# A change to a kernel

A Trainium2 kernel in raw Bass. Each change is traced through the code before it is run; then its result is given, and at the end why.

## The reference

~~~python
import numpy as np
import jax
import jax.numpy as jnp
def _softmax(x, axis=-1):
    return jax.nn.softmax(x, axis=axis)
def _gelu(x):
    return jax.nn.gelu(x, approximate=True)
def _silu(x):
    return jax.nn.silu(x)
def _sigmoid(x):
    return jax.nn.sigmoid(x)
def _layernorm(x, axis=-1, eps=1e-05):
    m = jnp.mean(x, axis=axis, keepdims=True)
    v = jnp.var(x, axis=axis, keepdims=True)
    return (x - m) / jnp.sqrt(v + eps)
def _scatter_add(tgt, idx, src, axis=0):
    return tgt.at[idx].add(src)
def _segment_sum(src, seg, n):
    return jax.ops.segment_sum(src, seg, n)
kernel_name = 'mk_adj_resnorm_d1_adj_r2_49085e'
def setup_inputs(seed: int=0):
    np.random.seed(seed)
    _w = jnp.asarray
    def _rec_inputs():
        import jax
        import jax.numpy as jnp
        _gk = jax.random.key(seed)
        x = -0.0006008 + 1.001 * jax.random.normal(jax.random.fold_in(_gk, 1), (8192, 128), jnp.float32)
        _a = jax.random.bernoulli(jax.random.fold_in(_gk, 2), 0.000976562, (8192, 8192))
        _a = jnp.logical_or(_a, jnp.eye(8192, dtype=bool))
        _af = _a.astype(jnp.float32)
        _af = _af * jax.random.uniform(jax.random.fold_in(_gk, 3), (8192, 8192), jnp.float32, 0.05, 1)
        adj = _af
        return (x, adj)
    x, adj = _rec_inputs()
    def _L0_gnn_setup():
        import jax, jax.numpy as jnp
        import numpy as np
        N = 5000
        F = 128
        key = jax.random.key(seed)
        k1, k2 = jax.random.split(key)
        x = jax.random.normal(k1, (N, F), dtype=jnp.float32)
        A = jax.random.uniform(k2, (N, N), dtype=jnp.float32)
        W = jnp.ones((F,), dtype=jnp.float32)
        return {'input': x, 'A': A, 'W': W}
    _L0_gnn_all = _L0_gnn_setup()
    _L0_gnn_in = {k: v for k, v in _L0_gnn_all.items() if k in ('W',)}
    del _L0_gnn_all
    return {'x': x, 'adj': adj, 'L0_gnn_W': _L0_gnn_in['W']}
def reference(x, adj, L0_gnn_W):
    import jax
    import jax.numpy as jnp
    def _L0_gnn_ref(input, A, W):
        import jax, jax.numpy as jnp
        import numpy as np
        N = 5000
        F = 128
        hidden = input * W
        return A @ hidden
    x = _layernorm(x + _L0_gnn_ref(x, adj, L0_gnn_W), axis=-1)
    return x
_drawn_inputs = setup_inputs
def setup_inputs(seed=0):
    import zlib
    import numpy as np
    out = dict(_drawn_inputs(seed))
    spreads = {'L0_gnn_W': (1.0, 0.2)}
    factors = {}
    for name, (base, spread) in spreads.items():
        noise = np.random.default_rng([zlib.crc32(name.encode()), seed]).standard_normal(out[name].shape)
        drawn = base * np.exp(spread * noise) if base else spread * noise
        out[name] = jnp.asarray(drawn.astype(out[name].dtype))
    for name, factor in factors.items():
        out[name] = (out[name] * factor).astype(out[name].dtype)
    return out
~~~

## The kernel

This version passes the check below.

~~~python
from contextlib import ExitStack
import concourse.bass as bass
from concourse import mybir
F32 = mybir.dt.float32
F32R = mybir.dt.float32r
ALU = mybir.AluOpType
ACT = mybir.ActivationFunctionType
P = 128
ROWS = 512
CHUNKS = 4
EPS = 1e-5
LINE = 2048
RAW = 6
HI = 3
LO = 3
XSEMS = 4
BANKS = 6
FIRST = 4
FINE = 3
APART = 12
LAST = 3
COPY_AFTER = 2
TURN_AFTER = 2
STATS_AFTER = 4
ROOT_AFTER = 6
NORM_AFTER = 7
STORE_AFTER = 16
def resnorm_program(nc, x, adj, w, ident, out):
    _, NC, F = x.shape
    TILES = adj.shape[0]
    TPG = NC // CHUNKS
    GROUPS = TILES // TPG
    BLOCKS = ROWS // P
    assert F == P and FINE <= min(FIRST, RAW) and GROUPS * ROWS == NC * P
    def tile_at(t):
        if t < FIRST * TPG:
            return t % FIRST, t // FIRST
        return t // TPG, t % TPG
    def last_tile(g):
        return FIRST * (TPG - 1) + g if g < FIRST else (g + 1) * TPG - 1
    def epilogue_from(g):
        if g == 0:
            return last_tile(FIRST - 1)
        return max(last_tile(g), epilogue_from(g - 1) + APART)
    def epilogue_of(t, after):
        return [g for g in range(GROUPS - 1) if epilogue_from(g) + after == t]
    def steps(t):
        if t < FINE:
            return [(slice(c, c + 1), t * CHUNKS + c + 1) for c in range(CHUNKS)]
        return [(slice(0, CHUNKS), made(t))]
    def made(t):
        return (t + 1) * CHUNKS if t < FINE else FINE * CHUNKS + t - FINE + 1
    WHOLE = [(g, 0, BLOCKS) for g in range(GROUPS - 1)]
    HALVES = [(GROUPS - 1, 0, BLOCKS // 2), (GROUPS - 1, BLOCKS // 2, BLOCKS)]
    def unit(g, b0):
        return g + (1 if b0 else 0)
    def last_bank(h):
        return (GROUPS + h) % BANKS
    with ExitStack() as ctx:
        def sb(name, shape, dt=F32, align=LINE):
            return ctx.enter_context(nc.sbuf_tensor(name, shape, dt, align_bytes=align))
        def sem(name):
            return ctx.enter_context(nc.semaphore(name))
        x_sb = sb("x_sb", [P, NC, F])
        x_hi = sb("x_hi", [P, NC, F], F32R)
        x_lo = sb("x_lo", [P, NC, F], F32R)
        raw = sb("raw", [P, RAW, CHUNKS, ROWS])
        a_hi = sb("a_hi", [P, HI, CHUNKS, ROWS], F32R)
        a_lo = sb("a_lo", [P, LO, CHUNKS, ROWS], F32R)
        yT = sb("yT", [P, ROWS])
        z = sb("z", [P, BLOCKS, F])
        o_sb = sb("o_sb", [P, BLOCKS, F])
        ident_sb = sb("ident_sb", [P, P])
        w_sb = sb("w_sb", [P, 1], align=32)
        stats = sb("stats", [P, BLOCKS, 6], align=32)
        moments = sb("moments", [P, BLOCKS, 2], align=32)
        neg_half = sb("neg_half", [P, BLOCKS], align=32)
        root = sb("root", [P, BLOCKS], align=32)
        rstd0 = sb("rstd0", [P, BLOCKS], align=32)
        newton = sb("newton", [P, BLOCKS], align=32)
        rstd = sb("rstd", [P, BLOCKS], align=32)
        eps = sb("eps", [P, 1], align=32)
        sums = ctx.enter_context(nc.psum_tensor("sums", [P, BANKS, ROWS], F32))
        turned = ctx.enter_context(nc.psum_tensor("turned", [P, BLOCKS, F], F32))
        consts_loaded = sem("consts_loaded")
        x_loaded = [sem(f"x_loaded{i}") for i in range(XSEMS)]
        first_loaded = [[sem(f"first_loaded{t}_{c}") for c in range(CHUNKS)] for t in range(FINE)]
        tile_loaded = [sem(f"tile_loaded{s}") for s in range(RAW)]
        x_hi_made = sem("x_hi_made")
        x_lo_made = sem("x_lo_made")
        hi_made = sem("hi_made")
        lo_made = sem("lo_made")
        tile_used = sem("tile_used")
        sums_copied = sem("sums_copied")
        sums_turned = sem("sums_turned")
        eps_made = sem("eps_made")
        half_summed = sem("half_summed")
        half_joined = sem("half_joined")
        z_made = sem("z_made")
        stats_made = sem("stats_made")
        moments_made = sem("moments_made")
        neg_half_made = sem("neg_half_made")
        root_made = sem("root_made")
        rstd0_made = sem("rstd0_made")
        newton_made = sem("newton_made")
        rstd_made = sem("rstd_made")
        rows_made = sem("rows_made")
        rows_stored = sem("rows_stored")
        CONSTS = 2 * 16
        def tile_landed(t):
            return 16 * (t // RAW + (0 if t % RAW < FINE else 1))
        block = ctx.enter_context(nc.Block())
        @block.sync
        def _(sp):
            def load_x(k):
                if k >= XSEMS:
                    sp.wait_ge(x_hi_made, k - XSEMS + 1)
                cs = slice(k * CHUNKS, (k + 1) * CHUNKS)
                sp.dma_start(x_sb[:, cs], x[:, cs]).then_inc(x_loaded[k % XSEMS], 16)
            def load(t):
                g, k = tile_at(t)
                if t >= RAW:
                    sp.wait_ge(lo_made, made(t - RAW))
                if t < FINE:
                    for c in range(CHUNKS):
                        sp.dma_start(raw[:, t, c], adj[g * TPG + k, :, c]).then_inc(first_loaded[t][c], 16)
                else:
                    sp.dma_start(raw[:, t % RAW], adj[g * TPG + k]).then_inc(tile_loaded[t % RAW], 16)
            def store(g, b0, b1):
                sp.wait_ge(rows_made, g * BLOCKS + b1)
                sp.dma_start(out[g, :, b0:b1], o_sb[:, b0:b1]).then_inc(rows_stored, 16)
            for t in range(TILES):
                g, k = tile_at(t)
                if g == 0:
                    load_x(k)
                load(t)
                if t == 2 * FIRST:
                    sp.dma_start(w_sb[:, :], w).then_inc(consts_loaded, 16)
                    sp.dma_start(ident_sb[:, :], ident).then_inc(consts_loaded, 16)
                for done in epilogue_of(t, STORE_AFTER):
                    store(*WHOLE[done])
            for done in range(GROUPS - 1):
                if epilogue_from(done) + STORE_AFTER >= TILES:
                    store(*WHOLE[done])
            for half in HALVES:
                store(*half)
            sp.wait_ge(rows_stored, 16 * (GROUPS + 1))
        @block.scalar
        def _(act):
            def split_x(k):
                cs = slice(k * CHUNKS, (k + 1) * CHUNKS)
                act.wait_ge(x_loaded[k % XSEMS], 16 * (k // XSEMS + 1))
                act.activation(x_hi[:, cs], x_sb[:, cs], ACT.Copy).then_inc(x_hi_made, 1)
            def split_tile(t):
                if t >= HI:
                    act.wait_ge(tile_used, t - HI + 1)
                for chunks, _ in steps(t):
                    if t < FINE:
                        act.wait_ge(first_loaded[t][chunks.start], 16)
                    else:
                        act.wait_ge(tile_loaded[t % RAW], tile_landed(t))
                    act.activation(a_hi[:, t % HI, chunks], raw[:, t % RAW, chunks], ACT.Copy)\
                       .then_inc(hi_made, 1)
            def copy_sums(g):
                act.wait_ge(tile_used, last_tile(g) + 1 if g < GROUPS - 1 else TILES - LAST)
                if g:
                    act.wait_ge(sums_turned, g)
                else:
                    act.wait_ge(consts_loaded, CONSTS)
                act.activation(yT[:, :], sums[:, g % BANKS], ACT.Copy, scale=w_sb[:, 0:1])\
                   .then_inc(sums_copied, 1)
            def take_root(g, b0, b1):
                act.wait_ge(moments_made, g * BLOCKS + b1)
                if g and b0 == 0:
                    act.wait_ge(rstd_made, g)
                act.activation(root[:, b0:b1], moments[:, b0:b1, 1], ACT.Sqrt, bias=eps[:, 0:1])\
                   .then_inc(root_made, 1)
            act.wait_ge(eps_made, 1)
            act.activation(root[0:1, 0:1], nc.const_aps.tensor(1.0, (1, 1), F32), ACT.Sqrt)
            for t in range(TILES):
                g, k = tile_at(t)
                if g == 0:
                    split_x(k)
                split_tile(t)
                for done in epilogue_of(t, COPY_AFTER):
                    copy_sums(done)
                for done in epilogue_of(t, ROOT_AFTER):
                    take_root(*WHOLE[done])
            copy_sums(GROUPS - 1)
            for half in HALVES:
                take_root(*half)
        @block.gpsimd
        def _(pool):
            for k in range(TPG):
                cs = slice(k * CHUNKS, (k + 1) * CHUNKS)
                pool.wait_ge(x_hi_made, k + 1)
                pool.tensor_tensor(x_lo[:, cs], x_sb[:, cs], x_hi[:, cs].bitcast(F32),
                                   ALU.subtract).then_inc(x_lo_made, 1)
        @block.vector
        def _(vec):
            def split_tile(t):
                if t >= LO:
                    vec.wait_ge(tile_used, t - LO + 1)
                for chunks, count in steps(t):
                    vec.wait_ge(hi_made, count)
                    vec.tensor_tensor(a_lo[:, t % LO, chunks], raw[:, t % RAW, chunks],
                                      a_hi[:, t % HI, chunks].bitcast(F32), ALU.subtract).then_inc(lo_made, 1)
            def join(g, b0, b1):
                h = unit(0, b0)
                vec.wait_ge(half_summed, h + 1)
                vec.wait_ge(sums_copied, GROUPS)
                vec.scalar_tensor_tensor(out=yT[:, b0 * P:b1 * P], in0=sums[:, last_bank(h), b0 * P:b1 * P],
                                         scalar=w_sb[:, 0:1], in1=yT[:, b0 * P:b1 * P],
                                         op0=ALU.mult, op1=ALU.add).then_inc(half_joined, 1)
            def residual(g, b0, b1):
                vec.wait_ge(sums_turned, unit(g, b0) + 1)
                vec.tensor_tensor(z[:, b0:b1], turned[:, b0:b1], x_sb[:, g * BLOCKS + b0:g * BLOCKS + b1],
                                  ALU.add).then_inc(z_made, 1)
                vec.wait_ge(z_made, unit(g, b0) + 1)
            def statistics(b0, b1):
                for b in range(b0, b1):
                    vec.bn_stats(stats[:, b], z[:, b]).then_inc(stats_made, 1)
            def variance(g, b0, b1):
                for b in range(b0, b1):
                    vec.wait_ge(stats_made, g * BLOCKS + b + 1)
                    vec.bn_aggr(moments[:, b], stats[:, b]).then_inc(moments_made, 1)
                vec.wait_ge(moments_made, g * BLOCKS + b1)
                vec.tensor_scalar(neg_half[:, b0:b1], moments[:, b0:b1, 1], -0.5, -0.5 * EPS,
                                  ALU.mult, ALU.add).then_inc(neg_half_made, 1)
            def refine(g, b0, b1):
                u = unit(g, b0)
                vec.wait_ge(root_made, u + 1)
                vec.reciprocal(rstd0[:, b0:b1], root[:, b0:b1]).then_inc(rstd0_made, 1)
                vec.wait_ge(rstd0_made, u + 1)
                vec.wait_ge(neg_half_made, u + 1)
                vec.tensor_tensor(newton[:, b0:b1], neg_half[:, b0:b1], rstd0[:, b0:b1], ALU.mult)\
                   .then_inc(newton_made, 1)
                vec.wait_ge(newton_made, 2 * u + 1)
                vec.tensor_tensor(newton[:, b0:b1], newton[:, b0:b1], rstd0[:, b0:b1], ALU.mult)\
                   .then_inc(newton_made, 1)
                vec.wait_ge(newton_made, 2 * u + 2)
                vec.scalar_tensor_tensor(out=rstd[:, b0:b1], in0=newton[:, b0:b1], scalar=1.5,
                                         in1=rstd0[:, b0:b1], op0=ALU.add, op1=ALU.mult)\
                   .then_inc(rstd_made, 1)
            def rows(g, b0, b1):
                vec.wait_ge(rstd_made, unit(g, b0) + 1)
                if g:
                    vec.wait_ge(rows_stored, 16 * g)
                for b in range(b0, b1):
                    vec.tensor_scalar(o_sb[:, b], z[:, b], moments[:, b, 0:1], rstd[:, b:b + 1],
                                      ALU.subtract, ALU.mult).then_inc(rows_made, 1)
            vec.memset(eps[:, :], EPS).then_inc(eps_made, 1)
            for t in range(TILES):
                split_tile(t)
                for done in epilogue_of(t, STATS_AFTER):
                    residual(*WHOLE[done])
                    statistics(0, BLOCKS // 2)
                for done in epilogue_of(t, STATS_AFTER + 1):
                    statistics(BLOCKS // 2, BLOCKS)
                    variance(*WHOLE[done])
                for done in epilogue_of(t, NORM_AFTER):
                    refine(*WHOLE[done])
                for done in epilogue_of(t, NORM_AFTER + 1):
                    rows(*WHOLE[done])
            first, second = HALVES
            join(*first)
            residual(*first)
            statistics(*first[1:])
            variance(*first)
            refine(*first)
            rows(*first)
            join(*second)
            residual(*second)
            statistics(*second[1:])
            variance(*second)
            refine(*second)
            rows(*second)
        @block.tensor
        def _(pe):
            def products(t):
                g, k = tile_at(t)
                bank = g % BANKS
                final = last_tile(g) if g < GROUPS - 1 else TILES - LAST - 1
                if g == 0:
                    pe.wait_ge(x_hi_made, k + 1)
                if k == 0 and g >= BANKS:
                    pe.wait_ge(sums_copied, g - BANKS + 1)
                def high(chunks):
                    for c in range(chunks.start, chunks.stop):
                        pe.matmul(sums[:, bank], x_hi[:, k * CHUNKS + c], a_hi[:, t % HI, c],
                                  start=(k == 0 and c == 0), stop=False)
                def low(chunks):
                    for c in range(chunks.start, chunks.stop):
                        mm = pe.matmul(sums[:, bank], x_hi[:, k * CHUNKS + c], a_lo[:, t % LO, c],
                                       start=False, stop=(t == final and c == CHUNKS - 1))
                    return mm
                def rest_of_x():
                    if g == 0:
                        pe.wait_ge(x_lo_made, k + 1)
                    for c in range(CHUNKS):
                        mm = pe.matmul(sums[:, bank], x_lo[:, k * CHUNKS + c], a_hi[:, t % HI, c],
                                       start=False, stop=False)
                    return mm
                if t < FINE:
                    for chunks, count in steps(t):
                        pe.wait_ge(hi_made, count)
                        high(chunks)
                        pe.wait_ge(lo_made, count)
                        low(chunks)
                    mm = rest_of_x()
                else:
                    pe.wait_ge(hi_made, made(t))
                    high(slice(0, CHUNKS))
                    rest_of_x()
                    pe.wait_ge(lo_made, made(t))
                    mm = low(slice(0, CHUNKS))
                mm.then_inc(tile_used, 1)
            def last_products(t, b0, b1, between=None):
                _, k = tile_at(t)
                rows = slice(b0 * P, b1 * P)
                bank = last_bank(unit(0, b0))
                pe.wait_ge(hi_made, made(t))
                for c in range(CHUNKS):
                    pe.matmul(sums[:, bank, rows], x_hi[:, k * CHUNKS + c], a_hi[:, t % HI, c, rows],
                              start=(t == TILES - LAST and c == 0), stop=False)
                for c in range(CHUNKS):
                    pe.matmul(sums[:, bank, rows], x_lo[:, k * CHUNKS + c], a_hi[:, t % HI, c, rows],
                              start=False, stop=False)
                if between:
                    turn(*between)
                pe.wait_ge(lo_made, made(t))
                for c in range(CHUNKS):
                    mm = pe.matmul(sums[:, bank, rows], x_hi[:, k * CHUNKS + c], a_lo[:, t % LO, c, rows],
                                   start=False, stop=(t == TILES - 1 and c == CHUNKS - 1))
                return mm
            def turn(g, b0, b1):
                if g < GROUPS - 1:
                    pe.wait_ge(sums_copied, g + 1)
                else:
                    pe.wait_ge(half_joined, unit(0, b0) + 1)
                if g == 0:
                    pe.wait_ge(consts_loaded, CONSTS)
                elif b0 == 0:
                    pe.wait_ge(z_made, g)
                for b in range(b0, b1):
                    mm = pe.transpose(turned[:, b], yT[:, b * P:(b + 1) * P], ident_sb[:, :])
                mm.then_inc(sums_turned, 1)
            for t in range(TILES - LAST):
                products(t)
                for done in epilogue_of(t, TURN_AFTER):
                    turn(*WHOLE[done])
            first, second = HALVES
            for t in range(TILES - LAST, TILES):
                mm = last_products(t, *first[1:])
            mm.then_inc(half_summed, 1)
            for t in range(TILES - LAST, TILES):
                mm = last_products(t, *second[1:], between=first if t == TILES - LAST else None)
            mm.then_inc(half_summed, 1)
            turn(*second)
def kernel(x, adj, L0_gnn_W):
    import numpy as np
    import concourse.bacc as bacc
    from concourse.bass_utils import run_bass_kernel_spmd
    n, f = x.shape
    groups, chunks = n // ROWS, n // P
    arrays = {
        "x_l": np.ascontiguousarray(np.asarray(x).reshape(chunks, P, f).transpose(1, 0, 2)),
        "adj_l": np.ascontiguousarray(
            np.asarray(adj).reshape(groups, ROWS, chunks // CHUNKS, CHUNKS, P).transpose(0, 2, 4, 3, 1)
        ).reshape(groups * chunks // CHUNKS, P, CHUNKS, ROWS),
        "w_l": np.asarray(L0_gnn_W).reshape(f, 1),
        "ident_l": np.eye(P, dtype=np.float32),
    }
    nc = bacc.Bacc("TRN2", target_bir_lowering=False, num_devices=1)
    aps = [nc.dram_tensor(name, a.shape, F32, kind="ExternalInput").ap() for name, a in arrays.items()]
    out = nc.dram_tensor("out_l", [groups, P, ROWS // P, f], F32, kind="ExternalOutput").ap()
    resnorm_program(nc, *aps, out)
    r = run_bass_kernel_spmd(nc, [arrays], core_ids=[0])
    return r.results[0]["out_l"].transpose(0, 2, 1, 3).reshape(n, f)
~~~

## The check

Each version is built for the chip and then run in the instruction-level simulator with its race detector on. The run must end, and the outputs must be finite and agree with the reference within bounds. A version can fail by a data race, a semaphore race, a deadlock, NaN or inf, wrong values, a read of memory that it has not written, or a refusal by the build. The simulator fills memory that was never written with NaN and refuses most reads of bytes that still belong to an earlier tile.

## Change 1, to the kernel above

~~~diff
--- before.py
+++ after.py
@@ -14,10 +14,12 @@
 HI = 3
 LO = 3
 XSEMS = 4
-BANKS = 6
-FIRST = 4
-FINE = 3
-APART = 12
+BANKS = 7
+FIRST = 6
+FINE = 4
+HALVED = 8
+APART = 10
+WARM = (9, 3, 5)
 LAST = 3
 COPY_AFTER = 2
 TURN_AFTER = 2
@@ -25,17 +27,18 @@
 ROOT_AFTER = 6
 NORM_AFTER = 7
 STORE_AFTER = 16
-def resnorm_program(nc, x, adj, w, ident, out):
-    _, NC, F = x.shape
-    TILES = adj.shape[0]
-    TPG = NC // CHUNKS
+def tile_at(t, tpg):
+    if t < FIRST * tpg:
+        return t % FIRST, t // FIRST
+    return t // tpg, t % tpg
+def resnorm_program(nc, x, head, adj, w, ident, out):
+    _, TPG, F = x.shape
+    F //= CHUNKS
+    TILES = FINE + adj.shape[0]
     GROUPS = TILES // TPG
     BLOCKS = ROWS // P
-    assert F == P and FINE <= min(FIRST, RAW) and GROUPS * ROWS == NC * P
-    def tile_at(t):
-        if t < FIRST * TPG:
-            return t % FIRST, t // FIRST
-        return t // TPG, t % TPG
+    assert F == P and GROUPS == TPG and CHUNKS * F == ROWS
+    assert FINE <= min(FIRST, RAW) and FINE + HALVED == 2 * RAW and FIRST < BANKS
     def last_tile(g):
         return FIRST * (TPG - 1) + g if g < FIRST else (g + 1) * TPG - 1
     def epilogue_from(g):
@@ -44,12 +47,12 @@
         return max(last_tile(g), epilogue_from(g - 1) + APART)
     def epilogue_of(t, after):
         return [g for g in range(GROUPS - 1) if epilogue_from(g) + after == t]
-    def steps(t):
-        if t < FINE:
-            return [(slice(c, c + 1), t * CHUNKS + c + 1) for c in range(CHUNKS)]
-        return [(slice(0, CHUNKS), made(t))]
-    def made(t):
-        return (t + 1) * CHUNKS if t < FINE else FINE * CHUNKS + t - FINE + 1
+    def pieces(t):
+        n = CHUNKS if t < FINE else 2 if t < FINE + HALVED else 1
+        return [slice(i * CHUNKS // n, (i + 1) * CHUNKS // n) for i in range(n)]
+    def made(t, i=None):
+        before = sum(len(pieces(u)) for u in range(min(t, FINE + HALVED))) + max(t - FINE - HALVED, 0)
+        return before + (len(pieces(t)) if i is None else i + 1)
     WHOLE = [(g, 0, BLOCKS) for g in range(GROUPS - 1)]
     HALVES = [(GROUPS - 1, 0, BLOCKS // 2), (GROUPS - 1, BLOCKS // 2, BLOCKS)]
     def unit(g, b0):
@@ -61,14 +64,14 @@
             return ctx.enter_context(nc.sbuf_tensor(name, shape, dt, align_bytes=align))
         def sem(name):
             return ctx.enter_context(nc.semaphore(name))
-        x_sb = sb("x_sb", [P, NC, F])
-        x_hi = sb("x_hi", [P, NC, F], F32R)
-        x_lo = sb("x_lo", [P, NC, F], F32R)
+        x_sb = sb("x_sb", [P, TPG, CHUNKS * F])
+        x_hi = sb("x_hi", [P, TPG, CHUNKS * F], F32R)
+        x_lo = sb("x_lo", [P, TPG, CHUNKS * F], F32R)
         raw = sb("raw", [P, RAW, CHUNKS, ROWS])
         a_hi = sb("a_hi", [P, HI, CHUNKS, ROWS], F32R)
         a_lo = sb("a_lo", [P, LO, CHUNKS, ROWS], F32R)
         yT = sb("yT", [P, ROWS])
-        z = sb("z", [P, BLOCKS, F])
+        z = sb("z", [P, BLOCKS * F])
         o_sb = sb("o_sb", [P, BLOCKS, F])
         ident_sb = sb("ident_sb", [P, P])
         w_sb = sb("w_sb", [P, 1], align=32)
@@ -81,11 +84,14 @@
         rstd = sb("rstd", [P, BLOCKS], align=32)
         eps = sb("eps", [P, 1], align=32)
         sums = ctx.enter_context(nc.psum_tensor("sums", [P, BANKS, ROWS], F32))
-        turned = ctx.enter_context(nc.psum_tensor("turned", [P, BLOCKS, F], F32))
+        turned = ctx.enter_context(nc.psum_tensor("turned", [P, BLOCKS * F], F32))
         consts_loaded = sem("consts_loaded")
         x_loaded = [sem(f"x_loaded{i}") for i in range(XSEMS)]
         first_loaded = [[sem(f"first_loaded{t}_{c}") for c in range(CHUNKS)] for t in range(FINE)]
+        half_loaded = [[sem(f"half_loaded{s}_{h}") for h in range(2)] for s in range(RAW)]
         tile_loaded = [sem(f"tile_loaded{s}") for s in range(RAW)]
+        first_x_loaded = sem("first_x_loaded")
+        zeros_made = sem("zeros_made")
         x_hi_made = sem("x_hi_made")
         x_lo_made = sem("x_lo_made")
         hi_made = sem("hi_made")
@@ -107,30 +113,43 @@
         rows_made = sem("rows_made")
         rows_stored = sem("rows_stored")
         CONSTS = 2 * 16
-        def tile_landed(t):
-            return 16 * (t // RAW + (0 if t % RAW < FINE else 1))
+        def piece_landed(t, i):
+            if t < FINE:
+                return first_loaded[t][i], 16
+            if t < FINE + HALVED:
+                return half_loaded[t % RAW][i], 16 * (1 if t < FINE + RAW else 2)
+            return tile_loaded[t % RAW], 16 * (t // RAW - 1)
+        def hi_of(t, chunks):
+            if t < TILES - 2:
+                return a_hi[:, t % HI, chunks]
+            return (x_lo if t == TILES - 1 else x_hi)[:, 0:CHUNKS][:, chunks]
+        def lo_of(t, chunks):
+            if t < TILES - 1:
+                return a_lo[:, t % LO, chunks]
+            return x_lo[:, CHUNKS:2 * CHUNKS][:, chunks]
         block = ctx.enter_context(nc.Block())
         @block.sync
         def _(sp):
             def load_x(k):
                 if k >= XSEMS:
-                    sp.wait_ge(x_hi_made, k - XSEMS + 1)
-                cs = slice(k * CHUNKS, (k + 1) * CHUNKS)
-                sp.dma_start(x_sb[:, cs], x[:, cs]).then_inc(x_loaded[k % XSEMS], 16)
+                    sp.wait_ge(x_hi_made, k - XSEMS + 2)
+                fs = slice(F if k == 0 else 0, CHUNKS * F)
+                sp.dma_start(x_sb[:, k, fs], x[:, k, fs]).then_inc(x_loaded[k % XSEMS], 16)
             def load(t):
-                g, k = tile_at(t)
                 if t >= RAW:
                     sp.wait_ge(lo_made, made(t - RAW))
-                if t < FINE:
-                    for c in range(CHUNKS):
-                        sp.dma_start(raw[:, t, c], adj[g * TPG + k, :, c]).then_inc(first_loaded[t][c], 16)
-                else:
-                    sp.dma_start(raw[:, t % RAW], adj[g * TPG + k]).then_inc(tile_loaded[t % RAW], 16)
+                for i, cs in enumerate(pieces(t)):
+                    landed, _ = piece_landed(t, i)
+                    if t >= FINE:
+                        sp.dma_start(raw[:, t % RAW, cs], adj[t - FINE, :, cs]).then_inc(landed, 16)
+                    elif (t, i) != (0, 0):
+                        sp.dma_start(raw[:, t, i], head[t, i]).then_inc(landed, 16)
             def store(g, b0, b1):
                 sp.wait_ge(rows_made, g * BLOCKS + b1)
                 sp.dma_start(out[g, :, b0:b1], o_sb[:, b0:b1]).then_inc(rows_stored, 16)
+            sp.dma_start(x_sb[:, 0, 0:F], x[:, 0, 0:F]).then_inc(first_x_loaded, 16)
             for t in range(TILES):
-                g, k = tile_at(t)
+                g, k = tile_at(t, TPG)
                 if g == 0:
                     load_x(k)
                 load(t)
@@ -148,19 +167,20 @@
         @block.scalar
         def _(act):
             def split_x(k):
-                cs = slice(k * CHUNKS, (k + 1) * CHUNKS)
+                fs = slice(F if k == 0 else 0, CHUNKS * F)
                 act.wait_ge(x_loaded[k % XSEMS], 16 * (k // XSEMS + 1))
-                act.activation(x_hi[:, cs], x_sb[:, cs], ACT.Copy).then_inc(x_hi_made, 1)
+                act.activation(x_hi[:, k, fs], x_sb[:, k, fs], ACT.Copy).then_inc(x_hi_made, 1)
             def split_tile(t):
-                if t >= HI:
+                if t >= TILES - 2:
+                    act.wait_ge(tile_used, (GROUPS - 1) * TPG + 2 * CHUNKS)
+                elif t >= HI:
                     act.wait_ge(tile_used, t - HI + 1)
-                for chunks, _ in steps(t):
-                    if t < FINE:
-                        act.wait_ge(first_loaded[t][chunks.start], 16)
-                    else:
-                        act.wait_ge(tile_loaded[t % RAW], tile_landed(t))
-                    act.activation(a_hi[:, t % HI, chunks], raw[:, t % RAW, chunks], ACT.Copy)\
-                       .then_inc(hi_made, 1)
+                for i, cs in enumerate(pieces(t)):
+                    landed, count = piece_landed(t, i)
+                    act.wait_ge(landed, count)
+                    act.activation(hi_of(t, cs), raw[:, t % RAW, cs], ACT.Copy).then_inc(hi_made, 1)
+                    if (t, i) == (0, 0):
+                        split_x(0)
             def copy_sums(g):
                 act.wait_ge(tile_used, last_tile(g) + 1 if g < GROUPS - 1 else TILES - LAST)
                 if g:
@@ -175,11 +195,14 @@
                     act.wait_ge(rstd_made, g)
                 act.activation(root[:, b0:b1], moments[:, b0:b1, 1], ACT.Sqrt, bias=eps[:, 0:1])\
                    .then_inc(root_made, 1)
+            act.dma_start(raw[:, 0, 0], head[0, 0]).then_inc(first_loaded[0][0], 16)
             act.wait_ge(eps_made, 1)
             act.activation(root[0:1, 0:1], nc.const_aps.tensor(1.0, (1, 1), F32), ACT.Sqrt)
+            act.wait_ge(first_x_loaded, 16)
+            act.activation(x_hi[:, 0, 0:F], x_sb[:, 0, 0:F], ACT.Copy).then_inc(x_hi_made, 1)
             for t in range(TILES):
-                g, k = tile_at(t)
-                if g == 0:
+                g, k = tile_at(t, TPG)
+                if g == 0 and k > 0:
                     split_x(k)
                 split_tile(t)
                 for done in epilogue_of(t, COPY_AFTER):
@@ -192,19 +215,19 @@
         @block.gpsimd
         def _(pool):
             for k in range(TPG):
-                cs = slice(k * CHUNKS, (k + 1) * CHUNKS)
-                pool.wait_ge(x_hi_made, k + 1)
-                pool.tensor_tensor(x_lo[:, cs], x_sb[:, cs], x_hi[:, cs].bitcast(F32),
-                                   ALU.subtract).then_inc(x_lo_made, 1)
+                pool.wait_ge(x_hi_made, k + 2)
+                if k == TPG - 1:
+                    pool.wait_ge(tile_used, 1)
+                pool.tensor_tensor(x_lo[:, k], x_sb[:, k], x_hi[:, k].bitcast(F32), ALU.subtract).then_inc(x_lo_made, 1)
         @block.vector
         def _(vec):
             def split_tile(t):
-                if t >= LO:
+                if LO <= t < TILES - 1:
                     vec.wait_ge(tile_used, t - LO + 1)
-                for chunks, count in steps(t):
-                    vec.wait_ge(hi_made, count)
-                    vec.tensor_tensor(a_lo[:, t % LO, chunks], raw[:, t % RAW, chunks],
-                                      a_hi[:, t % HI, chunks].bitcast(F32), ALU.subtract).then_inc(lo_made, 1)
+                for i, cs in enumerate(pieces(t)):
+                    vec.wait_ge(hi_made, made(t, i))
+                    vec.tensor_tensor(lo_of(t, cs), raw[:, t % RAW, cs],
+                                      hi_of(t, cs).bitcast(F32), ALU.subtract).then_inc(lo_made, 1)
             def join(g, b0, b1):
                 h = unit(0, b0)
                 vec.wait_ge(half_summed, h + 1)
@@ -214,12 +237,12 @@
                                          op0=ALU.mult, op1=ALU.add).then_inc(half_joined, 1)
             def residual(g, b0, b1):
                 vec.wait_ge(sums_turned, unit(g, b0) + 1)
-                vec.tensor_tensor(z[:, b0:b1], turned[:, b0:b1], x_sb[:, g * BLOCKS + b0:g * BLOCKS + b1],
+                vec.tensor_tensor(z[:, b0 * F:b1 * F], turned[:, b0 * F:b1 * F], x_sb[:, g, b0 * F:b1 * F],
                                   ALU.add).then_inc(z_made, 1)
                 vec.wait_ge(z_made, unit(g, b0) + 1)
             def statistics(b0, b1):
                 for b in range(b0, b1):
-                    vec.bn_stats(stats[:, b], z[:, b]).then_inc(stats_made, 1)
+                    vec.bn_stats(stats[:, b], z[:, b * F:(b + 1) * F]).then_inc(stats_made, 1)
             def variance(g, b0, b1):
                 for b in range(b0, b1):
                     vec.wait_ge(stats_made, g * BLOCKS + b + 1)
@@ -247,8 +270,9 @@
                 if g:
                     vec.wait_ge(rows_stored, 16 * g)
                 for b in range(b0, b1):
-                    vec.tensor_scalar(o_sb[:, b], z[:, b], moments[:, b, 0:1], rstd[:, b:b + 1],
+                    vec.tensor_scalar(o_sb[:, b], z[:, b * F:(b + 1) * F], moments[:, b, 0:1], rstd[:, b:b + 1],
                                       ALU.subtract, ALU.mult).then_inc(rows_made, 1)
+            vec.memset(x_lo[:, TPG - 1].bitcast(F32), 0.0).then_inc(zeros_made, 1)
             vec.memset(eps[:, :], EPS).then_inc(eps_made, 1)
             for t in range(TILES):
                 split_tile(t)
@@ -277,60 +301,69 @@
             rows(*second)
         @block.tensor
         def _(pe):
+            def zeros(n):
+                for _ in range(n):
+                    pe.matmul(sums[:, BANKS - 1], x_lo[:, TPG - 1, 0:P], x_lo[:, TPG - 1], start=True, stop=True)
             def products(t):
-                g, k = tile_at(t)
+                g, k = tile_at(t, TPG)
                 bank = g % BANKS
                 final = last_tile(g) if g < GROUPS - 1 else TILES - LAST - 1
-                if g == 0:
-                    pe.wait_ge(x_hi_made, k + 1)
+                if g == 0 and k > 0:
+                    pe.wait_ge(x_hi_made, k + 2)
                 if k == 0 and g >= BANKS:
                     pe.wait_ge(sums_copied, g - BANKS + 1)
                 def high(chunks):
                     for c in range(chunks.start, chunks.stop):
-                        pe.matmul(sums[:, bank], x_hi[:, k * CHUNKS + c], a_hi[:, t % HI, c],
+                        pe.matmul(sums[:, bank], x_hi[:, k, c * F:(c + 1) * F], hi_of(t, c),
                                   start=(k == 0 and c == 0), stop=False)
                 def low(chunks):
                     for c in range(chunks.start, chunks.stop):
-                        mm = pe.matmul(sums[:, bank], x_hi[:, k * CHUNKS + c], a_lo[:, t % LO, c],
+                        mm = pe.matmul(sums[:, bank], x_hi[:, k, c * F:(c + 1) * F], lo_of(t, c),
                                        start=False, stop=(t == final and c == CHUNKS - 1))
                     return mm
                 def rest_of_x():
                     if g == 0:
                         pe.wait_ge(x_lo_made, k + 1)
                     for c in range(CHUNKS):
-                        mm = pe.matmul(sums[:, bank], x_lo[:, k * CHUNKS + c], a_hi[:, t % HI, c],
+                        mm = pe.matmul(sums[:, bank], x_lo[:, k, c * F:(c + 1) * F], hi_of(t, c),
                                        start=False, stop=False)
                     return mm
                 if t < FINE:
-                    for chunks, count in steps(t):
-                        pe.wait_ge(hi_made, count)
-                        high(chunks)
-                        pe.wait_ge(lo_made, count)
-                        low(chunks)
+                    for i, cs in enumerate(pieces(t)):
+                        if t == 0 and i < len(WARM):
+                            zeros(WARM[i])
+                        if t == 0 and i < 2:
+                            pe.wait_ge(x_hi_made, i + 1)
+                        pe.wait_ge(hi_made, made(t, i))
+                        high(cs)
+                        pe.wait_ge(lo_made, made(t, i))
+                        low(cs)
                     mm = rest_of_x()
                 else:
-                    pe.wait_ge(hi_made, made(t))
-                    high(slice(0, CHUNKS))
+                    for i, cs in enumerate(pieces(t)):
+                        pe.wait_ge(hi_made, made(t, i))
+                        high(cs)
                     rest_of_x()
-                    pe.wait_ge(lo_made, made(t))
-                    mm = low(slice(0, CHUNKS))
+                    for i, cs in enumerate(pieces(t)):
+                        pe.wait_ge(lo_made, made(t, i))
+                        mm = low(cs)
                 mm.then_inc(tile_used, 1)
             def last_products(t, b0, b1, between=None):
-                _, k = tile_at(t)
+                _, k = tile_at(t, TPG)
                 rows = slice(b0 * P, b1 * P)
                 bank = last_bank(unit(0, b0))
                 pe.wait_ge(hi_made, made(t))
                 for c in range(CHUNKS):
-                    pe.matmul(sums[:, bank, rows], x_hi[:, k * CHUNKS + c], a_hi[:, t % HI, c, rows],
+                    pe.matmul(sums[:, bank, rows], x_hi[:, k, c * F:(c + 1) * F], hi_of(t, c)[:, rows],
                               start=(t == TILES - LAST and c == 0), stop=False)
                 for c in range(CHUNKS):
-                    pe.matmul(sums[:, bank, rows], x_lo[:, k * CHUNKS + c], a_hi[:, t % HI, c, rows],
+                    pe.matmul(sums[:, bank, rows], x_lo[:, k, c * F:(c + 1) * F], hi_of(t, c)[:, rows],
                               start=False, stop=False)
                 if between:
                     turn(*between)
                 pe.wait_ge(lo_made, made(t))
                 for c in range(CHUNKS):
-                    mm = pe.matmul(sums[:, bank, rows], x_hi[:, k * CHUNKS + c], a_lo[:, t % LO, c, rows],
+                    mm = pe.matmul(sums[:, bank, rows], x_hi[:, k, c * F:(c + 1) * F], lo_of(t, c)[:, rows],
                                    start=False, stop=(t == TILES - 1 and c == CHUNKS - 1))
                 return mm
             def turn(g, b0, b1):
@@ -343,8 +376,9 @@
                 elif b0 == 0:
                     pe.wait_ge(z_made, g)
                 for b in range(b0, b1):
-                    mm = pe.transpose(turned[:, b], yT[:, b * P:(b + 1) * P], ident_sb[:, :])
+                    mm = pe.transpose(turned[:, b * F:(b + 1) * F], yT[:, b * P:(b + 1) * P], ident_sb[:, :])
                 mm.then_inc(sums_turned, 1)
+            pe.wait_ge(zeros_made, 1)
             for t in range(TILES - LAST):
                 products(t)
                 for done in epilogue_of(t, TURN_AFTER):
@@ -363,11 +397,14 @@
     from concourse.bass_utils import run_bass_kernel_spmd
     n, f = x.shape
     groups, chunks = n // ROWS, n // P
+    tiles = chunks // CHUNKS
+    adj_t = np.asarray(adj).reshape(groups, ROWS, tiles, CHUNKS, P).transpose(0, 2, 4, 3, 1)
+    order = [tile_at(t, tiles) for t in range(groups * tiles)]
     arrays = {
-        "x_l": np.ascontiguousarray(np.asarray(x).reshape(chunks, P, f).transpose(1, 0, 2)),
-        "adj_l": np.ascontiguousarray(
-            np.asarray(adj).reshape(groups, ROWS, chunks // CHUNKS, CHUNKS, P).transpose(0, 2, 4, 3, 1)
-        ).reshape(groups * chunks // CHUNKS, P, CHUNKS, ROWS),
+        "x_l": np.ascontiguousarray(np.asarray(x).reshape(chunks, P, f).transpose(1, 0, 2))
+               .reshape(P, tiles, CHUNKS * f),
+        "head_l": np.stack([adj_t[g, k].transpose(1, 0, 2) for g, k in order[:FINE]]),
+        "adj_l": np.stack([adj_t[g, k] for g, k in order[FINE:]]),
         "w_l": np.asarray(L0_gnn_W).reshape(f, 1),
         "ident_l": np.eye(P, dtype=np.float32),
     }
~~~

### Trace

1. The diff, hunk by hunk.
   - Constants: `BANKS = 7`, `FIRST = 6`, `FINE = 4`, `HALVED = 8`, `APART = 10`, `WARM`.
   - `tile_at` moves to module level. Shapes now come from `x` as [128, 16, 512], and `head` is a new input.
   - `steps` becomes `pieces`, with a new `made`.
   - x tensors become [P, 16, 512]; `z` and `turned` become flat.
   - New semaphores are `half_loaded`, `first_x_loaded` and `zeros_made`. New helpers are `piece_landed`, `hi_of` and `lo_of`.
   - sync: first x chunk apart, `head`/`adj` split, halved loads.
   - scalar: its own DMA, split of x chunk 0, late tiles written into `x_hi`/`x_lo`.
   - gpsimd: counts shifted by one, plus a `tile_used` wait.
   - vector: memset of `x_lo[:, 15]`, last tile's low part in `x_lo`.
   - tensor: `zeros`, piecewise waits.
   - host: arrays reordered.

2. Shapes. n = 8192 gives TPG = 16, `F //= CHUNKS` gives 128, TILES = 4 + 252 = 256, GROUPS = 16. The asserts hold: 512 == 512, 4 + 8 == 12, 6 < 7. `head_l` is [4, 4, 128, 512], so `head[t, i]` matches `raw[:, t, i]`. The remaining tiles follow `order`, so `adj[t - FINE]` is tile t. The parameter order of `resnorm_program` matches the dictionary. SBUF sizes are unchanged.

3. PSUM room. `sums` takes 7 × 2 KiB and `turned` 2 KiB, which is exactly 8 banks. The Trainium skill's PSUM page gives 8 banks per partition, so it fits.

4. Do the counts of `made` agree with the increments? Tiles 0..3 have 4 pieces, 4..11 have 2, later ones 1. So made(0) = 4, made(3) = 16, made(4) = 18, made(11) = 32, made(12) = 33. Scalar and vector each increment once per piece in the same order, and `made(t, i)` adds i + 1. They agree.

5. Can a load semaphore mix two DMAs? t = 4 uses `half_loaded[4]` to 16, and t = 10 uses it to 32. Load 10 waits `lo_made` ≥ made(4) = 18, which follows the wait on the first. t = 6..9 use slots 0..3 at 16; t = 11 uses slot 5 at 32. t = 12 gives `tile_loaded[0]` 16·(2−1) = 16, t = 18 gives 32, and t = 255 gives 16·41 as the 41st load of slot 3. Each of these waits has one DMA in flight per semaphore.

6. x counting. The first chunk raises `x_hi_made` to 1, `split_x(0)` to 2, `split_x(k)` to k + 2. `load_x(4)` waits 2, after the wait on `x_loaded[0]`. Tensor waits 1 before chunk 0, 2 before chunk 1, and k + 2 for later k in group 0. Gpsimd waits k + 2, so all of `x_sb[:, k]` and `x_hi[:, k]` exist.
   Startup order on scalar: its DMA, `eps_made`, first x, piece 0 of tile 0, then the rest of x. Sync issues both x loads without any wait. No cycle appears.

7. The warm-up zeros. Could they read unwritten bytes or race with gpsimd? `vec.memset(x_lo[:, TPG - 1].bitcast(F32), 0.0).then_inc(zeros_made, 1)` precedes `pe.wait_ge(zeros_made, 1)`. Gpsimd rewrites that slice only at k = 15, after `pool.wait_ge(tile_used, 1)`, whose increment comes from tile 0's last matmul. The TensorE page says matmuls complete in program order, so all 17 zero matmuls are done. They write bank 6; its first real user is group 6 at t = 96 with `start=True`, which overwrites. No reader sees it before then.
   An open point is the operand type: the bytes are written as F32 and read as F32R. The Trainium skill does not say that a builder refuses this, and zero needs no rounding. It stays a small risk.

8. Bank reuse. With APART 10 the epilogues start at 95, 105, ..., 155 (g = 6), ..., 225 (g = 13), 239 (g = 14). Group 7 takes bank 0 at t = 112 after `sums_copied` ≥ 1, which is issued at scalar step 97. Group 13 takes bank 6 at 208 after 7 copies (step 157). Group 15 takes bank 1 at 240 after 9 (step 177). No wait depends on a later step.
   The last halves use banks (16 + h) % 7 = 2 and 3, last held by groups 9 and 10. `last_products` has no copy wait, but `turn(14)` at t = 241 waited `sums_copied` ≥ 15 on the same engine. Covered.

9. Does the shorter APART clash in the epilogue buffers? `residual(g)` at +14 relative to the previous epilogue follows `rows(g-1)` at +8 on vector. `variance(g)` at +15 also follows. `take_root(g)` waits `rstd_made` ≥ g. `rows(1)` at t = 113 waits for store 0, issued at t = 111, before loads 112 and 113 that vector already needed. Store 14 falls at 239 + 16 = 255, still inside the loop, so it is issued once.

10. Late tiles written over x operands. `hi_of(254)` is `x_hi[:, 0:4]`, `hi_of(255)` is `x_lo[:, 0:4]`, `lo_of(255)` is `x_lo[:, 4:8]`. The last readers are group 15's tiles 240..247, with k = 0..7. Scalar waits `(GROUPS - 1) * TPG + 2 * CHUNKS` = 248, meaning tiles 0..247 finished. Tiles 248 onward use k = 8..15, and the last three use k = 13, 14, 15. No live operand is lost.
    Vector skips its wait at 255, but it already waited `tile_used` ≥ 252 at 254, and `hi_made` carries scalar's 248 too. Tile 254's low part uses `a_lo[2]`, freed by tile 251, count 252. Tile 253's parts use slot 1, freed by tile 250, count 251. Gpsimd's earlier accesses are ordered through `x_lo_made` and `tile_used`.
    Shapes: `x_hi[:, 0:4]` is [128, 4, 512], so `[:, c][:, rows]` gives [128, 256]. Legal.

11. Products and tail. For tiles 4..11, `high` runs per piece, then `rest_of_x`, then `low` per piece, and the last `mm` increments. Each group sums the same three products. `residual` reads `x_sb[:, g, b0 * F:b1 * F]`, which is chunk 4g + b, the group's own rows because GROUPS == TPG. `turn(second)` waits `half_joined` 2, which vector reaches after `residual(first)`, so the shared `turned` bank is not read and written together.

12. Weighing. No fault was found. The riskiest new accesses are the writes into `x_hi` and `x_lo` by the last two tiles, closed by the wait for 248. The remaining doubt is the F32 memset feeding an F32R matmul at build time. The forecast is a pass.

Verdict before the run: it passes the check (chance of passing: 83 in 100).

### Result

The version passed the check.

## Why change 1 passed

A near version deadlocked:

~~~text
DeadlockException: Deadlock detected!
simulate(): machine quiescent with 51 timeline(s) still parked — deadlock:
  core 0 I-1586: parked on SemWait { wait: SyncWait { sync_type: semaphore, id: 141, ant_name: Some("x_hi_made"), wait_mode: sem_ge_imm, wait_value: Some(2), wait_reg: None }, receive_overhead_ns: 35 }
  core 0 I-1623: parked on SemWait { wait: SyncWait { sync_type: semaphore, id: 143, ant_name: Some("hi_made"), wait_mode: sem_ge_imm, wait_value: Some(1), wait_reg: None }, receive_overhead_ns: 7 }
[cut]
~~~

From that version to this one:

~~~diff
--- before.py
+++ after.py
@@ -196,4 +196,5 @@
                 act.activation(root[:, b0:b1], moments[:, b0:b1, 1], ACT.Sqrt, bias=eps[:, 0:1])\
                    .then_inc(root_made, 1)
+            act.dma_start(raw[:, 0, 0], head[0, 0]).then_inc(first_loaded[0][0], 16)
             act.wait_ge(eps_made, 1)
             act.activation(root[0:1, 0:1], nc.const_aps.tensor(1.0, (1, 1), F32), ACT.Sqrt)
~~~

The easiest place to break is the load of tile 0's first chunk, which this change moves from sync to scalar. Sync's loop now skips it with `elif (t, i) != (0, 0)`, so the only load of tile 0's first chunk into `raw[:, 0, 0]` (later tiles reuse the slot), and the only increment of `first_loaded[0][0]`, is `act.dma_start(raw[:, 0, 0], head[0, 0]).then_inc(first_loaded[0][0], 16)`. It stands ahead of scalar's own wait on that semaphore. In the tile loop, `act.wait_ge(landed, count)` needs 16 there.

The near version lacks exactly that line. Scalar then stops in `split_tile(0)`. `hi_made` stays 0, which matches the printed park on `hi_made` 1; tensor and vector both wait for that value, and the message does not say which of them I-1623 is. `split_x(0)` comes after piece (0, 0), so `x_hi_made` stays at 1 from the first chunk. The park on 2 is likely gpsimd's `pool.wait_ge(x_hi_made, k + 2)` at k = 0, since sync stops earlier, in `load(6)`, on `lo_made` 4.

The rule comes from the code and the message: a `wait_ge` whose increment no instruction issues never ends.

The late writes into `x_hi` and `x_lo` are kept right by the wait for `tile_used` 248.

The trace in hindsight. Step 6 decided the startup: it lists scalar's DMA first and follows `x_hi_made` through 1, 2 and k + 2. It does not quote sync's skip of (0, 0) or count the single increment of `first_loaded[0][0]`, and step 5 counts only `half_loaded` and `tile_loaded`. The line whose absence deadlocks the near version was therefore listed rather than checked. Steps 8 to 10 recount correctly: copies at 97, 157 and 177, banks 2 and 3, and 15 · 16 + 8 = 248. The pass settles, for the build and simulator, step 7's doubt about a memset through an F32 view feeding F32R matmuls. A chip run of this was not run.

To carry over. When a change moves one load of a loop to another engine's queue, check that the skipped iteration's semaphore still has exactly one issuer, placed ahead of any wait on that queue that depends on it.
